# A change to a kernel

A Trainium2 kernel in raw Bass. Each change is traced through the code before it is run; then its result is given, and at the end why.

## The inputs

From the reference program:

~~~python
kernel_name = 'mk_hybrid_d1_jaxref_r4_f16a58'
~~~

The reference program's inputs, by name, type and shape:

~~~text
L0_attn_a_x: float32 [1, 2048, 512]
L0_attn_a_Wq: float32 [384, 512]
L0_attn_a_Wk: float32 [384, 512]
L0_attn_a_Wv: float32 [768, 512]
L0_attn_a_Wa: float32 [6, 512]
L0_attn_a_Wb: float32 [6, 512]
L0_attn_a_A_log: float32 [6]
L0_attn_a_dt_bias: float32 [6]
L0_attn_a_conv_q_w: float32 [384, 1, 4]
L0_attn_a_conv_k_w: float32 [384, 1, 4]
L0_attn_a_conv_v_w: float32 [768, 1, 4]
L0_attn_a_Wg: float32 [768, 512]
L0_attn_a_norm_w: float32 [128]
L0_attn_a_Wo: float32 [512, 768]
L0_attn_b_nu_log: float32 [64]
L0_attn_b_theta_log: float32 [64]
L0_attn_b_B_re: float32 [64, 512]
L0_attn_b_B_im: float32 [64, 512]
L0_attn_b_C_re: float32 [512, 64]
L0_attn_b_C_im: float32 [512, 64]
L0_attn_b_D: float32 [512]
L0_ffn_gate_w: float32 [32, 512]
L0_ffn_gate_bias: float32 [32]
L0_ffn_w1: float32 [32, 512, 256]
L0_ffn_w2: float32 [32, 256, 512]
L0_ffn_w3: float32 [32, 512, 256]
L0_ffn_shared_gate: float32 [512, 512]
L0_ffn_shared_up: float32 [512, 512]
L0_ffn_shared_down: float32 [512, 512]
~~~

## The kernel

This version passes the check below. Parts that the changes do not touch are left out, as marked.

~~~python
from contextlib import ExitStack
import numpy as np
import concourse.bass as bass
from concourse import mybir
F32 = mybir.dt.float32
F32R = mybir.dt.float32r
U32 = mybir.dt.uint32
ALU = mybir.AluOpType
ACT = mybir.ActivationFunctionType
AX = mybir.AxisListType
T = 2048
D = 512
NT = 16
H = 6
DK = 64
E = 32
TB = 256
# ... lines 18 to 20 left out
C_ID, C_TRI, C_STRI = 0, 128, 256
# ... lines 22 to 28 left out
BK, RG, NP = 32, 4, 96
# ... lines 30 to 59 left out
    def at(self, name, i):
        return self.sem, self.by * (i * len(self.names) + self.names.index(name) + 1) if i >= 0 else 0
    def did(self, name, i):
        self.n += self.by
        assert (self.sem, self.n) == self.at(name, i), (name, i)
        return self.sem, self.by
# ... lines 66 to 69 left out
        self.engine, self.seen = engine, {}
    def wait_ge(self, sem, value):
        if value > self.seen.get(sem, 0):
            self.engine.wait_ge(sem, value)
            self.seen[sem] = value
def program(nc, a, out):
    ctx = ExitStack()
    with ctx:
# ... lines 78 to 81 left out
        def steps(name, what, by=1):
            return Steps(sem(name), what, by)
        def sb(name, shape, dt=F32, c=ctx):
            return c.enter_context(nc.sbuf_tensor(name, shape, dt))
        PS = ctx.enter_context(nc.psum_tensor("PS", [128, 8, 512], F32))
        X = sb("X", [128, NT, D])
        CON = sb("CON", [128, C_N])
        ones = sb("ones", [128, 128])
        ident = CON[:, C_ID:C_ID + 128]
# ... lines 91 to 106 left out
        att = ExitStack()
        W = sb("W", [128, 4, 2304], c=att)
        WO = sb("WO", [128, H, D], c=att)
        WAB = sb("WAB", [128, 4, 12], c=att)
        CW = sb("CW", [128, 12, 4], c=att)
        SM = sb("SM", [128, 16], c=att)
# ... lines 113 to 119 stand in the diff
        cacc = sb("cacc", [128, 2, 2, TB], c=att)
        th = sb("th", [128, 2, TB], c=att)
        sq = sb("sq", [128, 6, TB], c=att)
        rn = sb("rn", [128, NT, 12], c=att)
        za = sb("za", [128, NT, H], c=att)
# ... lines 125 to 133 left out
        eC = sb("eC", [128, NT, 3], c=att)
        nb = sb("nb", [128, NT, H], c=att)
        kh = sb("kh", [128, 3, 2, DK], c=att)
        kd = sb("kd", [128, 2, 3, 2, DK], c=att)
        khT = sb("khT", [128, 2, 3, 128], c=att)
        V = sb("V", [128, 3, H, 128], c=att)
        Dm = sb("Dm", [128, H, 128], c=att)
# ... lines 141 to 149 left out
        S = sb("S", [128, 2, 3, 128], c=att)
        o = sb("o", [128, H, 128], c=att)
        gs = sb("gs", [128, H, 128], c=att)
# ... lines 153 to 157 left out
        d_w = [sem(f"d_w{i}") for i in range(3)]
        d_ls, d_ti = sem("d_ls"), steps("d_ti", "in", 16)
        d_tb = [steps(f"d_tb{j}", "out", 16) for j in range(2)]
# ... lines 161 to 166 left out
        A_XN = steps("a_xn", "xb0 xb1 be z1 z2 z3")
        P_GG = steps("p_gg", "G")
        V_GG = steps("v_gg", "G dG0 neG dG")
        A_GG = steps("a_gg", "eC eG dG")
        P_PROJ = steps("p_proj", "pair")
        A_PROJ = steps("a_proj", "raw cacc th")
        G_PROJ = steps("g_proj", "head halo")
        V_PROJ = steps("v_proj", "a0 b0 a1 b1 a2 b2 act")
        A_NRM = steps("a_nrm", "sq rn")
        P_NRM = steps("p_nrm", "ss")
# ... lines 177 to 183 stand in the diff
        G_SOL = steps("g_sol", " ".join(f"{x}{s}" for s in range(BK - 1) for x in "ma"))
# ... lines 185 to 191 stand in the diff
        A_WO = steps("a_wo", "wo")
        A_TAB = steps("a_tab", "th e1 e2 ln x1 x2 sq")
        V_TAB = steps("v_tab", "sp m1 m2 m3 c4 t1 t2 t3 t4 t5 t6 u")
        V_ROT = steps("v_rot", "a w0 w1 b w2 w3 c w4 w5")
        A_ROT = steps("a_rot", "s1 s0")
        def cols(x, h):
            return x[:, h * 128:h * 128 + 128]
        def grp(x, gr):
            return x[:, 3 * gr:3 * gr + 3, :].rearrange("p h n -> p (h n)")
# ... lines 201 to 204 left out
        def beats(track):
            xn, proj, prep, solve, outp, extra = track
            for s in range(NT + 5):
                for b in range(BEATS):
# ... lines 209 to 216 left out
                    if s % 2 == 0 and s < NT:
                        xn(s // 2, b)
# ... lines 219 to 225 stand in the diff
            e.dma_start(SM[:, :], a["small"]).then_inc(d_sm, 16)
            e.dma_start(WAB[:, :, :], a["wab"].rearrange("(c p) n -> p c n", p=128)).then_inc(d_wab, 16)
            e.dma_start(CW[:, :, :], a["convw"].rearrange("(c p) n -> p c n", p=128)).then_inc(d_cw, 16)
            w.wait_ge(d_x[0], 16)
            for j in range(3):
                e.dma_start(W[:, :, 768 * j:768 * j + 768], wv[:, :, 768 * j:768 * j + 768]).then_inc(d_w[j], 16)
                w.wait_ge(d_w[j], 16)
            e.dma_start(WO[:, :, :], a["wo"].rearrange("(c p) n -> p c n", p=128)).then_inc(d_wo, 16)
# ... lines 234 to 236 left out
            for ch in range(NT):
# ... lines 238 to 246 left out
                e.dma_start(uu[0:NP, :, :], a["unit"].rearrange("p (i t) -> p i t", t=BK)).then_inc(*d_ui.did("in", ch))
# ... lines 248 to 252 left out
                w.wait_ge(*V_SOL.at("W1", ch - 1))
                for k in range(4):
# ... lines 255 to 280 stand in the diff
                        c, v = 3 * half + p, at.index(b)
# ... lines 282 to 294 stand in the diff
                    w.wait_ge(*bank7[0])
                    gf = g[:, two(B), :].rearrange("p i h -> p (i h)")
                    e.matmul(PS[:, 7, 0:12], triu, gf, start=True, stop=True)
                    e.matmul(PS[:, 7, 16:28], ones[:, :], gf, start=True, stop=True).then_inc(*P_GG.did("G", B))
                    bank7[0] = A_GG.at("eC", B)
                if half == 1 and b == 4:
                    w.wait_ge(*A_NRM.at("sq", B))
                    w.wait_ge(*bank7[0])
# ... lines 303 to 305 left out
                            ins = e.matmul(PS[:, 7, o0:o0 + 4:3], sq[:, j, cl * 128:cl * 128 + 128], CON[:, C_BONE:C_BONE + 2], start=True, stop=True)
                    ins.then_inc(*P_NRM.did("ss", B))
# ... lines 308 to 326 stand in the diff
                    for h in range(H):
# ... lines 328 to 339 stand in the diff
                            r = slice(64 * gr, 64 * gr + 64)
                            ins = e.matmul(cols(PS[:, 3 + gr, :], j), khT[r, ch % 2, j, :], khT[r, ch % 2, j, :], start=True, stop=True)
                    ins.then_inc(*P_PREP.did("kk", ch))
                if b == 12:
                    w.wait_ge(*V_PREP.at("N1", ch))
                    for j in range(3):
                        for gr in range(2):
                            r = slice(64 * gr, 64 * gr + 64)
                            ins = e.matmul(cols(PS[:, 3 + gr, :], j), khT[r, ch % 2, j, :], qb[r, q3, j, cs], start=True, stop=True)
                    ins.then_inc(*P_PREP.did("kq", ch))
# ... lines 350 to 373 stand in the diff
                        ins.then_inc(*P_SOL.did(f"f{gr}", ch))
            def outp(ch, b):
                s2, f2, q3, x3, cs = ch % 3, ch % 2, ch // 2 % 3, ch // 2 % 3, span(ch)
                So, Y = S[:, ch % 2, :, :], V[:, s2, :, :]
                if b == 0:
                    w.wait_ge(*A_PREP.at("khT", ch))
                    w.wait_ge(*G_INI.at("S", 0))
                    w.wait_ge(*V_OUT.at("S", ch - 1))
                    w.wait_ge(*A_OUT.at("oT1", ch - 1))
                    w.wait_ge(*V_OUT.at("x", ch - 1))
                    for j in range(3):
                        for gr in range(2):
                            r = slice(64 * gr, 64 * gr + 64)
                            ins = e.matmul(cols(PS[:, 5 + gr, :], j), khT[r, ch % 2, j, :], So[r, j, :], start=True, stop=True)
                    ins.then_inc(*P_OUT.did("kS", ch))
                if b == 1:
                    w.wait_ge(*V_OUT.at("X", ch))
                    for gr in range(2):
                        w.wait_ge(*V_SOL.at(f"f{gr}", ch))
                        for h in range(3 * gr, 3 * gr + 3):
                            ins = e.matmul(cols(PS[:, 5 + gr, :], h % 3), Rf[:, f2, h, :], Y[:, h, :], start=True, stop=True)
# ... lines 395 to 412 stand in the diff
                        w.wait_ge(*V_OUT.at(f"o{gr}", ch))
# ... lines 414 to 427 stand in the diff
                            ins = e.transpose(cols(PS[:, 5 + gr, :], h % 3), o[:, h, :], ident)
                        ins.then_inc(*P_OUT.did(f"oT{gr}", ch))
                if 12 <= b < 15:
                    if b == 12:
                        w.wait_ge(*A_WO.at("wo", 0))
                        w.wait_ge(*A_OUT.at("oT0", ch))
                    if b == 13:
                        w.wait_ge(*A_OUT.at("oT1", ch))
                    for h in (2 * (b - 12), 2 * (b - 12) + 1):
                        if h == 3:
                            w.wait_ge(*A_OUT.at("oT1", ch))
                        ins = e.matmul(PS[:, 5, :], gs[:, h, :], WO[:, h, :], start=h == 0, stop=h == 5)
                    if b == 14:
                        ins.then_inc(*P_OUT.did("wo", ch))
            beats((xn, proj, prep, solve, outp, idle))
        def act_attention(e, w):
            e.dma_start(LS[:, 0:2], a["lsm"]).then_inc(d_ls, 16)
# ... lines 445 to 460 stand in the diff
                    e.activation(s2, z2, ACT.Abs).then_inc(*A_XN.did("z1", B))
                    w.wait_ge(*A_XN.at("z1", B))
                    e.activation(s2, s2, ACT.Exp, scale=-1.0).then_inc(*A_XN.did("z2", B))
                    w.wait_ge(*A_XN.at("z2", B))
                    e.activation(s2, s2, ACT.Ln, bias=1.0).then_inc(*A_XN.did("z3", B))
            def proj(B, half, b):
                for p, at in enumerate(PAIRS):
# ... lines 468 to 474 stand in the diff
                        w.wait_ge(*G_PROJ.at("halo", n - 1))
                        e.activation(raw[:, :, 3:3 + TB], pair, ACT.Copy).then_inc(*A_PROJ.did("raw", n))
                        w.wait_ge(*V_PROJ.at("act", n - 2))
                        for v in range(2):
                            ins = e.activation(cacc[:, n % 2, v, :], pair[:, v, :], ACT.Copy, scale=CW[:, 2 * c + v, 3:4])
                        ins.then_inc(*A_PROJ.did("cacc", n))
# ... lines 481 to 484 left out
                if half == 0 and b == 5:
                    Cp = PS[:, 7, 16:28].rearrange("p (i h) -> p i h", h=H)
                    tt = two(B)
                    w.wait_ge(*V_GG.at("dG0", B))
                    e.activation(eC[0:64, tt, :], Cp[0:64, :, 0:3], ACT.Exp)
                    e.activation(eC[64:128, tt, :], Cp[64:128, :, 3:6], ACT.Exp).then_inc(*A_GG.did("eC", B))
                    e.activation(eG[:, tt, :], G[:, tt, :], ACT.Exp).then_inc(*A_GG.did("eG", B))
                    e.activation(dG[:, tt, :], dG[:, tt, :], ACT.Exp).then_inc(*A_GG.did("dG", B))
                if half == 1 and b == 1:
# ... lines 494 to 500 stand in the diff
                    w.wait_ge(*V_NRM.at("ss", B))
# ... lines 502 to 522 stand in the diff
            def outp(ch, b):
                Y = V[:, ch % 3, :, :]
                if b == 0 and ch == 0:
                    w.wait_ge(d_wo, 16)
                    w.wait_ge(d_sm, 16)
                    e.activation(WO[:, :, :], WO[:, :, :], ACT.Copy, scale=SM[:, 12:13]).then_inc(*A_WO.did("wo", 0))
                if b == 1:
                    for gr in range(2):
                        w.wait_ge(*P_OUT.at(f"Y{gr}", ch))
# ... lines 532 to 544 stand in the diff
                if b == 11:
                    w.wait_ge(*V_OUT.at("ss", ch))
                    for gr in range(2):
                        w.wait_ge(*P_OUT.at(f"oT{gr}", ch))
                        e.activation(grp(gs, gr), PS[:, 5 + gr, 0:384], ACT.Copy).then_inc(*A_OUT.did(f"oT{gr}", ch))
            def tables(s, b):
# ... lines 551 to 573 left out
                if n < 4 and b in (11, 13):
                    j = (13 - b) // 2
                    dst = (gs, o)[j][:, 0:4, :].rearrange("p h n -> p (h n)")
# ... lines 577 to 582 left out
        def dve_attention(e, w):
            w.wait_ge(d_con, 16)
            e.tensor_copy(trr[:, :], triu).then_inc(*V_INI.did("trr", 0))
            def xn(B, b):
                tt = two(B)
                if b == 0:
# ... lines 589 to 591 left out
                    for u in range(2):
                        w.wait_ge(*V_XN.at(f"st{u}", B))
# ... lines 594 to 611 stand in the diff
                    e.reciprocal(beta[:, tt, :], beta[:, tt, :]).then_inc(*V_XN.did("b2", B))
                    w.wait_ge(*V_XN.at("b2", B))
                    e.tensor_scalar(nb[:, tt, :], beta[:, tt, :], -1.0, None, ALU.mult).then_inc(*V_XN.did("nb", B))
                    w.wait_ge(*A_XN.at("z3", B))
                    e.scalar_tensor_tensor(sp[:, tt, :], z2, 0.0, sp[:, tt, :], ALU.max, ALU.add).then_inc(*V_XN.did("sp", B))
# ... lines 617 to 623 left out
            def proj(B, half, b):
                tt = two(B)
                for p, at in enumerate(PAIRS):
                    c = 3 * half + p
                    n = 6 * B + c
                    if b == at[1] + 2:
                        w.wait_ge(*A_PROJ.at("cacc", n))
                        w.wait_ge(*G_PROJ.at("head", n))
                        for j in range(3):
                            for v in range(2):
                                if j:
                                    w.wait_ge(*V_PROJ.at(f"{'ab'[v]}{j - 1}", n))
                                e.scalar_tensor_tensor(cacc[:, n % 2, v, :], raw[:, v, j:j + TB], CW[:, 2 * c + v, j:j + 1], cacc[:, n % 2, v, :], ALU.mult, ALU.add).then_inc(*V_PROJ.did(f"{'ab'[v]}{j}", n))
                    if b == at[1] + 4:
# ... lines 638 to 650 stand in the diff
                    Gp = PS[:, 7, 0:12].rearrange("p (i h) -> p i h", h=H)
                    Cp = PS[:, 7, 16:28].rearrange("p (i h) -> p i h", h=H)
                    w.wait_ge(*P_GG.at("G", B))
                    e.tensor_copy(G[:, tt, :], Gp).then_inc(*V_GG.did("G", B))
                    w.wait_ge(*V_GG.at("G", B))
                    e.tensor_tensor(dG[:, tt, :], Cp, G[:, tt, :], ALU.subtract).then_inc(*V_GG.did("dG0", B))
                if half == 0 and b == 6:
# ... lines 658 to 660 left out
                    e.tensor_tensor(dG[:, tt, :], dG[:, tt, :], beta[:, tt, :], ALU.mult).then_inc(*V_GG.did("dG", B))
                if half == 1 and b == 5:
                    w.wait_ge(*P_NRM.at("ss", B))
                    e.tensor_scalar(rn[:, tt, :].rearrange("p i n -> p (i n)"), PS[:, 7, 0:24], 4e-6, None, ALU.add).then_inc(*V_NRM.did("ss", B))
                if half == 1 and b == 7:
                    w.wait_ge(*A_NRM.at("rn", B))
# ... lines 667 to 680 stand in the diff
                        ins = e.tensor_scalar(Dm[:, h, :], cols(PS[:, 3 + h // 3, :], h % 3), G[:, ch, h:h + 1], 0.0, ALU.subtract, ALU.min)
                    ins.then_inc(*V_PREP.did("D0", ch))
                if b == 8:
                    w.wait_ge(*A_PREP.at("D", ch))
                    w.wait_ge(*V_XN.at("nb", B))
# ... lines 686 to 692 stand in the diff
                    w.wait_ge(*P_SOL.at("k1", ch - 2))
                    for gr in range(2):
                        e.tensor_tensor(grp(NTm[:, n2, :, :], gr), PS[:, 3 + gr, 0:384], grp(Dm, gr), ALU.mult).then_inc(*V_PREP.did(f"N{gr}", ch))
                if b == 12:
                    w.wait_ge(*P_PREP.at("kq", ch))
                    w.wait_ge(*P_OUT.at("PY1", ch - 2))
                    for gr in range(2):
# ... lines 700 to 720 stand in the diff
                        e.tensor_tensor(x, pb, x, ALU.add).then_inc(*V_SOL.did(f"f{gr}", ch))
            def outp(ch, b):
                B, s2 = ch // 2, ch % 3
                Y = V[:, s2, :, :]
                So, Sn = S[:, ch % 2, :, :], S[:, (ch + 1) % 2, :, :]
                if b == 0:
                    w.wait_ge(*P_OUT.at("kS", ch))
                    w.wait_ge(*V_GG.at("neG", B))
                    w.wait_ge(*A_PREP.at("V", ch))
                    for h in range(H):
                        ins = e.scalar_tensor_tensor(Y[:, h, :], cols(PS[:, 5 + h // 3, :], h % 3), neG[:, ch, h:h + 1], Y[:, h, :], ALU.mult, ALU.add)
                    ins.then_inc(*V_OUT.did("X", ch))
                if b == 2:
                    w.wait_ge(*P_OUT.at("S", ch))
                    w.wait_ge(*A_GG.at("eC", B))
# ... lines 736 to 744 stand in the diff
                    if ch == 0:
                        w.wait_ge(*d_tb[0].at("out", 3))
                    for gr in range(2):
                        e.tensor_tensor(o[:, 3 * gr:3 * gr + 3, :], PS[:, 5 + gr, 0:384].rearrange("p (h n) -> p h n", n=128),
                                        eG[:, ch, 3 * gr:3 * gr + 3].unsqueeze(2).to_broadcast([128, 3, 128]), ALU.mult).then_inc(*V_OUT.did(f"o{gr}", ch))
                if b == 4:
                    for gr in range(2):
# ... lines 752 to 762 stand in the diff
                    w.wait_ge(*V_NRM.at("rn", B))
                    e.tensor_scalar(qs[:, :], rn[:, ch, 0:6], 0.125, None, ALU.mult).then_inc(*V_OUT.did("qs", ch))
                if b == 9:
                    w.wait_ge(*A_OUT.at("sq", ch))
                    w.wait_ge(*V_OUT.at("n1", ch - 1))
                    e.tensor_reduce(ms[:, :], gs[:, :, :], AX.X, ALU.add).then_inc(*V_OUT.did("ss", ch))
                    w.wait_ge(*V_OUT.at("ss", ch))
                    e.scalar_tensor_tensor(ms[:, :], ms[:, :], 1.0 / 128, qs[:, :], ALU.mult, ALU.mult).then_inc(*V_OUT.did("ms0", ch))
                    w.wait_ge(*V_OUT.at("ms0", ch))
                    e.tensor_tensor(ms[:, :], ms[:, :], qs[:, :], ALU.mult).then_inc(*V_OUT.did("ms1", ch))
                    w.wait_ge(*V_OUT.at("ms1", ch))
                    e.tensor_scalar(ms[:, :], ms[:, :], 4e-5, None, ALU.add).then_inc(*V_OUT.did("ms2", ch))
                if b == 10:
# ... lines 776 to 784 stand in the diff
                    e.bn_aggr(bmv[:, ch, :], bst[:, ch, :]).then_inc(*V_OUT.did("ag", ch))
            def tables(s, b):
# ... lines 787 to 815 left out
                xb = XB[:, 2, :, :].rearrange("p k n -> p (k n)")
# ... lines 817 to 838 left out
        def pool_attention(e, w):
# ... lines 840 to 850 left out
            def proj(B, half, b):
                for p, at in enumerate(PAIRS):
# ... lines 853 to 859 left out
                    if b == at[1] + 1:
                        w.wait_ge(*A_PROJ.at("raw", n))
                        w.wait_ge(*G_PROJ.at("head", n))
                        e.tensor_copy(halo[:, 2 * c:2 * c + 2, :], raw[:, :, TB:TB + 3]).then_inc(*G_PROJ.did("halo", n))
            def prep(ch, b):
                if b == 4:
                    w.wait_ge(*V_PREP.at("kh", ch))
# ... lines 867 to 881 stand in the diff
                        w.wait_ge(*d_nn.at("3", ch))
                        w.wait_ge(*d_ui.at("in", ch))
                    else:
                        w.wait_ge(*G_SOL.at(f"a{s - 1}", ch))
                    e.tensor_tensor(t, uu[0:NP, 0:r, s:s + 1].to_broadcast([NP, r, c]), nn[0:NP, s:s + 1, s + 1:BK].to_broadcast([NP, r, c]), ALU.mult).then_inc(*G_SOL.did(f"m{s}", ch))
# ... lines 887 to 894 stand in the diff
                    e.tensor_tensor(ms[:, :], ms[:, :], pw[:, 0:6], ALU.pow).then_inc(*G_OUT.did("pow", ch))
                    w.wait_ge(*G_OUT.at("pow", ch))
                    w.wait_ge(*V_OUT.at("qs", ch))
                    e.tensor_tensor(ms[:, :], ms[:, :], qs[:, :], ALU.mult).then_inc(*G_OUT.did("ms", ch))
            beats((xn, proj, prep, solve, outp, idle))
        def attention_done(w):
            w.wait_ge(*P_OUT.at("wo", NT - 1))
# ... lines 902 to 1101 left out
        def pe_mixture(e, w, m):
# ... lines 1103 to 1121 left out
            def shared(r, b):
                n = r % 4
                if b < 8:
                    f, j = b // 2, b % 2
                    bank = 4 + 2 * (f % 2) + j
# ... lines 1127 to 1166 left out
            def back(n, b):
# ... lines 1168 to 1178 left out
                if 3 <= b < 7:
                    j = b - 3
                    bank, lt = 1 + 2 * (j % 2), slice(j * 128, j * 128 + 128)
# ... lines 1182 to 1200 left out
            def hidden(m, x):
                y = m * E + x
                bank = 2 + x % 2
# ... lines 1204 to 1278 left out
        def dve_mixture(e, w, m):
# ... lines 1280 to 1293 left out
            def shared(r, b):
                if 2 <= b <= 8 and b % 2 == 0:
                    f = b // 2 - 1
                    s, pg, pu = sth[:, f % 2, :], PS[:, 4 + 2 * (f % 2), :], PS[:, 5 + 2 * (f % 2), :]
# ... lines 1298 to 1318 left out
                    e.tensor_scalar(sc[:, :, :], sc[:, :, :], 1.0, None, ALU.add).then_inc(*V_GT.did("s1", m))
# ... lines 1320 to 1322 left out
                    e.tensor_tensor(sbi[:, :, :], sc[:, :, :], GB[:, :].unsqueeze(1).to_broadcast([128, NT, E]), ALU.add).then_inc(*V_GT.did("sb", m))
# ... lines 1324 to 1332 left out
                    e.tensor_tensor(gsum[:, :, :], m8[:, :, :, 0], m8[:, :, :, 1], ALU.add).then_inc(*V_GT.did("gs", m))
# ... lines 1334 to 1469 left out
            def hidden(m, x):
                y = m * E + x
                s, bank = eth[:, x % 2, :], 2 + x % 2
# ... lines 1473 to 1591 left out
~~~

## The check

Each version is built for the chip and then run in the instruction-level simulator with its race detector on. The run must end, and the outputs must be finite and agree with the reference within bounds. A version can fail by a data race, a semaphore race, a deadlock, NaN or inf, wrong values, a read of memory that it has not written, or a refusal by the build. The simulator fills memory that was never written with NaN and refuses most reads of bytes that still belong to an earlier tile.

## Change 1, to the kernel above

~~~diff
--- before.py
+++ after.py
@@ -113,7 +113,8 @@
         trr = sb("trr", [128, 128], F32R, c=att)
         xnt = sb("xnt", [128, D], c=att)
         XB = sb("XB", [128, 3, 4, TB], c=att)
-        kv = sb("kv", [128, 2, 9, TB], c=att)
+        kc = sb("kc", [128, 2, 3, TB], c=att)
+        vc = sb("vc", [128, 6, TB], c=att)
         qb = sb("qb", [128, 3, 3, TB], c=att)
         raw = sb("raw", [128, 2, 3 + TB], c=att)
         halo = sb("halo", [128, 12, 3], c=att)
@@ -177,7 +178,7 @@
         V_NRM = steps("v_nrm", "ss rn")
         P_PREP = steps("p_prep", "kT vT D khT kk kq")
         V_PREP = steps("v_prep", "kh D0 D N0 N1 P")
-        A_PREP = steps("a_prep", "V khT D")
+        A_PREP = steps("a_prep", "V D khT")
         G_PREP = steps("g_prep", "kd N0 N1")
         d_nw, d_nn, d_uw, d_ud = (steps(n, "0 1 2 3", 16) for n in ("d_nw", "d_nn", "d_uw", "d_ud"))
         d_ui = steps("d_ui", "in", 16)
@@ -185,7 +186,7 @@
         P_SOL = steps("p_sol", "k0 k1 v0 v1 w0 w1 f0 f1")
         V_SOL = steps("v_sol", "T K0 K1 W0 W1 f0 f1")
         A_SOL = steps("a_sol", "w0 w1")
-        P_OUT = steps("p_out", "kS Y0 Y1 S qS PY0 PY1 g0 g1 oT0 oT1 wo")
+        P_OUT = steps("p_out", "kS Y0 Y1 S qS g0 PY0 PY1 g1 oT0 oT1 wo")
         V_OUT = steps("v_out", "X S o0 o1 o2 o3 s0 m0 s1 m1 qs ss ms0 ms1 ms2 n0 n1 x st ag")
         A_OUT = steps("a_out", "Y0 Y1 g0 g1 sq oT0 oT1")
         G_OUT = steps("g_out", "pow ms")
@@ -219,7 +220,8 @@
                     extra(s, b)
         def idle(*_):
             pass
-        PAIRS = ((1, 2), (7, 8), (10, 11))
+        PAIRS = ((0, 1), (6, 7), (9, 10))
+        PBANK = (7, 7, 2)
         def sp_attention(e, w):
             e.dma_start(CON[:, :], a["consts"]).then_inc(d_con, 16)
             e.dma_start(X[:, 0:4, :], xv[:, 0:4, :]).then_inc(d_x[0], 16)
@@ -255,26 +257,26 @@
                     r = slice(BK * k, BK * k + BK)
                     e.dma_start(Ud[r, :, r], ubd[k].rearrange("h i g t -> (i g) h t")).then_inc(*d_ud.did(str(k), ch))
         def pe_attention(e, w):
-            bank7 = [A_XN.at("xb0", -1)]
+            bank7, bank2 = [A_XN.at("xb0", -1)], [A_XN.at("xb0", -1)]
             def xn(B, b):
-                if b in (6, 12):
-                    u = b // 12
+                if b in (6, 8):
+                    u = b // 8
                     w.wait_ge(d_con, 16)
                     w.wait_ge(*V_XN.at(f"xn{u}", B))
-                    w.wait_ge(*bank7[0])
+                    w.wait_ge(*bank2[0])
                     for k in range(4):
-                        ins = e.transpose(cols(PS[:, 7, :], k), cols(xnt, k), ident)
+                        ins = e.transpose(cols(PS[:, 2, :], k), cols(xnt, k), ident)
                     ins.then_inc(*P_XN.did(f"xt{u}", B))
-                    bank7[0] = A_XN.at(f"xb{u}", B)
-                if b == 14:
+                    bank2[0] = A_XN.at(f"xb{u}", B)
+                if b == 12:
                     w.wait_ge(d_wab, 16)
                     w.wait_ge(*A_XN.at("xb1", B))
-                    w.wait_ge(*bank7[0])
+                    w.wait_ge(*bank2[0])
                     for u in range(2):
                         for k in range(4):
-                            ins = e.matmul(PS[:, 7, u * 12:u * 12 + 12], XB[:, B % 3, k, u * 128:u * 128 + 128], WAB[:, k, :], start=k == 0, stop=k == 3)
+                            ins = e.matmul(PS[:, 2, u * 12:u * 12 + 12], XB[:, B % 3, k, u * 128:u * 128 + 128], WAB[:, k, :], start=k == 0, stop=k == 3)
                     ins.then_inc(*P_XN.did("ab", B))
-                    bank7[0] = A_XN.at("be", B)
+                    bank2[0] = A_XN.at("be", B)
             def proj(B, half, b):
                 for p, at in enumerate(PAIRS):
                     if b in at:
@@ -282,13 +284,14 @@
                         ct = 2 * c + v
                         w.wait_ge(d_w[ct // 6], 16)
                         w.wait_ge(*A_XN.at("xb1", B))
+                        held = bank2 if PBANK[p] == 2 else bank7
                         if v == 0:
-                            w.wait_ge(*bank7[0])
+                            w.wait_ge(*held[0])
                         for k in range(4):
-                            ins = e.matmul(PS[:, 7, v * TB:v * TB + TB], W[:, k, ct * 128:ct * 128 + 128], XB[:, B % 3, k, :], start=k == 0, stop=k == 3)
+                            ins = e.matmul(PS[:, PBANK[p], v * TB:v * TB + TB], W[:, k, ct * 128:ct * 128 + 128], XB[:, B % 3, k, :], start=k == 0, stop=k == 3)
                         if v == 1:
                             ins.then_inc(*P_PROJ.did("pair", 6 * B + c))
-                            bank7[0] = A_PROJ.at("cacc", 6 * B + c)
+                            held[0] = A_PROJ.at("cacc", 6 * B + c)
                 if half == 0 and b == 4:
                     w.wait_ge(*G_INI.at("ones", 0))
                     w.wait_ge(*V_XN.at("g", B))
@@ -308,19 +311,19 @@
                     bank7[0] = V_NRM.at("ss", B)
             def prep(ch, b):
                 k2, cs, s2, q3 = ch // 2 % 2, span(ch), ch % 3, ch // 2 % 3
-                if b == 0:
+                if b == 2:
                     w.wait_ge(*V_PROJ.at("act", 6 * (ch // 2) + 5))
                     w.wait_ge(*V_PREP.at("P", ch - 1))
                     for j in range(3):
-                        ins = e.transpose(cols(PS[:, 3, :], j), kv[:, k2, j, cs], ident)
+                        ins = e.transpose(cols(PS[:, 3, :], j), kc[:, k2, j, cs], ident)
                     ins.then_inc(*P_PREP.did("kT", ch))
-                if b == 2:
+                if b == 4:
                     w.wait_ge(*V_PREP.at("kh", ch))
                     for gr in range(2):
                         for j in range(3):
-                            ins = e.transpose(cols(PS[:, 3 + gr, :], j), kv[:, k2, 3 + 3 * gr + j, cs], ident)
+                            ins = e.transpose(cols(PS[:, 3 + gr, :], j), vc[:, 3 * gr + j, cs], ident)
                     ins.then_inc(*P_PREP.did("vT", ch))
-                if b == 4:
+                if b == 6:
                     w.wait_ge(*V_XN.at("gh1", ch // 2))
                     w.wait_ge(*V_INI.at("trr", 0))
                     w.wait_ge(*A_PREP.at("V", ch))
@@ -328,12 +331,12 @@
                         for p in range(2):
                             ins = e.matmul(cols(PS[:, 3 + h // 3, :], h % 3), gh[:, p, ch, h:h + 1].to_broadcast([128, 128]), trr[:, :], start=p == 0, stop=p == 1)
                     ins.then_inc(*P_PREP.did("D", ch))
-                if b == 6:
+                if b == 8:
                     w.wait_ge(*V_PREP.at("D0", ch))
                     for j in range(3):
                         ins = e.transpose(cols(PS[:, 3, :], j), kh[:, j, :, :].rearrange("p g d -> p (g d)"), ident)
                     ins.then_inc(*P_PREP.did("khT", ch))
-                if b == 9:
+                if b == 10:
                     w.wait_ge(*A_PREP.at("khT", ch))
                     for j in range(3):
                         for gr in range(2):
@@ -350,24 +353,24 @@
             def solve(ch, b):
                 for gr in range(2):
                     heads = range(3 * gr, 3 * gr + 3)
-                    if b == 9:
+                    if b == 11:
                         w.wait_ge(*V_SOL.at("T", ch))
                         w.wait_ge(*G_PREP.at(f"N{gr}", ch))
                         w.wait_ge(*V_SOL.at(f"f{gr}", ch - 1))
                         for h in heads:
                             ins = e.matmul(cols(PS[:, gr, :], h % 3), NTm[:, ch % 2, h, :], Td[:, h, :], start=True, stop=True)
                         ins.then_inc(*P_SOL.did(f"k{gr}", ch))
-                    if b == 10:
+                    if b == 12:
                         w.wait_ge(*V_SOL.at(f"K{gr}", ch))
                         for h in heads:
                             ins = e.matmul(cols(PS[:, gr, :], h % 3), KT[:, h, :], Ud[:, h, :], start=True, stop=True)
                         ins.then_inc(*P_SOL.did(f"v{gr}", ch))
-                    if b == 11:
+                    if b == 13:
                         w.wait_ge(*V_SOL.at(f"W{gr}", ch))
                         for h in heads:
                             ins = e.matmul(cols(PS[:, gr, :], h % 3), KT[:, h, :], Rf[:, ch % 2, h, :], start=True, stop=True)
                         ins.then_inc(*P_SOL.did(f"w{gr}", ch))
-                    if b == 12:
+                    if b == 14:
                         w.wait_ge(*A_SOL.at(f"w{gr}", ch))
                         for h in heads:
                             ins = e.matmul(cols(PS[:, gr, :], h % 3), KT[:, h, :], Td[:, h, :], start=True, stop=True)
@@ -395,18 +398,28 @@
                         ins.then_inc(*P_OUT.did(f"Y{gr}", ch))
                 if b == 2:
                     w.wait_ge(*G_PREP.at("kd", ch))
+                    w.wait_ge(*bank2[0])
                     for gr in range(2):
                         w.wait_ge(*A_OUT.at(f"Y{gr}", ch))
                         for j in range(3):
-                            ins = e.matmul(PS[64 * gr:64 * gr + 64, 5, j * 128:j * 128 + 128], kd[:, ch % 2, j, gr, :], Y[:, 3 * gr + j, :], start=True, stop=True)
+                            ins = e.matmul(PS[64 * gr:64 * gr + 64, 2, j * 128:j * 128 + 128], kd[:, ch % 2, j, gr, :], Y[:, 3 * gr + j, :], start=True, stop=True)
                     ins.then_inc(*P_OUT.did("S", ch))
-                if b == 3:
-                    w.wait_ge(*V_OUT.at("S", ch))
+                    bank2[0] = V_OUT.at("S", ch)
                     for j in range(3):
                         for gr in range(2):
                             r = slice(64 * gr, 64 * gr + 64)
                             ins = e.matmul(cols(PS[:, 5 + gr, :], j), qb[r, q3, j, cs], So[r, j, :], start=True, stop=True)
                     ins.then_inc(*P_OUT.did("qS", ch))
+                if b in (3, 5):
+                    gr = b // 5
+                    bank = 2 + 3 * gr
+                    w.wait_ge(d_w[2], 16)
+                    w.wait_ge(*(V_OUT.at("o2", ch) if gr else bank2[0]))
+                    for k in range(4):
+                        ins = e.matmul(PS[:, bank, 0:384], XB[:, x3, k, cs], W[:, k, 1536 + 384 * gr:1920 + 384 * gr], start=k == 0, stop=k == 3)
+                    ins.then_inc(*P_OUT.did(f"g{gr}", ch))
+                    if gr == 0:
+                        bank2[0] = V_OUT.at("s0", ch)
                 if b == 4:
                     w.wait_ge(*V_PREP.at("P", ch))
                     for gr in range(2):
@@ -414,14 +427,8 @@
                         for h in range(3 * gr, 3 * gr + 3):
                             ins = e.matmul(cols(PS[:, 5 + gr, :], h % 3), P[:, ch % 2, h, :], Y[:, h, :], start=True, stop=True)
                         ins.then_inc(*P_OUT.did(f"PY{gr}", ch))
-                if b in (5, 6):
-                    gr = b - 5
-                    w.wait_ge(d_w[2], 16)
-                    w.wait_ge(*V_OUT.at(f"o{2 + gr}", ch))
-                    for k in range(4):
-                        ins = e.matmul(PS[:, 5 + gr, 0:384], XB[:, x3, k, cs], W[:, k, 1536 + 384 * gr:1920 + 384 * gr], start=k == 0, stop=k == 3)
-                    ins.then_inc(*P_OUT.did(f"g{gr}", ch))
                 if b == 11:
+                    w.wait_ge(*V_OUT.at("s1", ch))
                     for gr in range(2):
                         w.wait_ge(*V_OUT.at(f"n{gr}", ch))
                         for h in range(3 * gr, 3 * gr + 3):
@@ -445,16 +452,16 @@
             w.wait_ge(d_sm, 16)
             e.activation(ea[:, :], SM[:, H:2 * H], ACT.Exp).then_inc(*A_INI.did("ea", 0))
             def xn(B, b):
-                if b in (6, 12):
-                    u = b // 12
+                if b in (6, 8):
+                    u = b // 8
                     w.wait_ge(*P_XN.at(f"xt{u}", B))
                     w.wait_ge(*P_PROJ.at("pair", 6 * (B - 3) + 5))
                     w.wait_ge(*P_OUT.at("g1", 2 * (B - 3) + 1))
                     if B == 2:
                         w.wait_ge(*A_ROT.at("s0", 3))
-                    e.activation(XB[:, B % 3, :, u * 128:u * 128 + 128], PS[:, 7, :].rearrange("p (k n) -> p k n", k=4), ACT.Copy).then_inc(*A_XN.did(f"xb{u}", B))
-                if b == 15:
-                    ab = PS[:, 7, 0:24].rearrange("p (i n) -> p i n", n=12)
+                    e.activation(XB[:, B % 3, :, u * 128:u * 128 + 128], PS[:, 2, :].rearrange("p (k n) -> p k n", k=4), ACT.Copy).then_inc(*A_XN.did(f"xb{u}", B))
+                if b == 13:
+                    ab = PS[:, 2, 0:24].rearrange("p (i n) -> p i n", n=12)
                     z2, s2 = za[:, two(B), :], sp[:, two(B), :]
                     w.wait_ge(*V_XN.at("za", B))
                     e.activation(beta[:, two(B), :], ab[:, :, H:12], ACT.Exp, scale=-1.0).then_inc(*A_XN.did("be", B))
@@ -468,7 +475,7 @@
                     c = 3 * half + p
                     n = 6 * B + c
                     if b == at[1] + 1:
-                        pair = PS[:, 7, :].rearrange("p (c n) -> p c n", c=2)
+                        pair = PS[:, PBANK[p], :].rearrange("p (c n) -> p c n", c=2)
                         w.wait_ge(d_cw, 16)
                         w.wait_ge(*P_PROJ.at("pair", n))
                         w.wait_ge(*V_PROJ.at("b2", n - 1))
@@ -494,7 +501,7 @@
                     w.wait_ge(*V_PROJ.at("act", 6 * B + 2))
                     w.wait_ge(*P_NRM.at("ss", B - 1))
                     for j in range(6):
-                        src = qb[:, B % 3, j, :] if j < 3 else kv[:, B % 2, j - 3, :]
+                        src = qb[:, B % 3, j, :] if j < 3 else kc[:, B % 2, j - 3, :]
                         ins = e.activation(sq[:, j, :], src, ACT.Square)
                     ins.then_inc(*A_NRM.did("sq", B))
                 if half == 1 and b == 6:
@@ -502,21 +509,21 @@
                     e.activation(rn[:, two(B), :], rn[:, two(B), :], ACT.Sqrt).then_inc(*A_NRM.did("rn", B))
             def prep(ch, b):
                 s2 = ch % 3
-                if b == 2:
+                if b == 4:
                     w.wait_ge(*P_PREP.at("vT", ch))
                     w.wait_ge(*P_OUT.at("PY1", ch - 3))
                     for gr in range(2):
                         ins = e.activation(grp(V[:, s2, :, :], gr), PS[:, 3 + gr, 0:384], ACT.Copy, scale=0.5)
                     ins.then_inc(*A_PREP.did("V", ch))
-                if b == 6:
+                if b == 7:
+                    w.wait_ge(*V_PREP.at("D0", ch))
+                    e.activation(Dm[:, :, :], Dm[:, :, :], ACT.Exp).then_inc(*A_PREP.did("D", ch))
+                if b == 8:
                     w.wait_ge(*P_PREP.at("khT", ch))
                     w.wait_ge(*P_OUT.at("kS", ch - 2))
                     e.activation(khT[:, ch % 2, :, :], PS[:, 3, 0:384].rearrange("p (j n) -> p j n", n=128), ACT.Copy).then_inc(*A_PREP.did("khT", ch))
-                if b == 7:
-                    w.wait_ge(*V_PREP.at("D0", ch))
-                    e.activation(Dm[:, :, :], Dm[:, :, :], ACT.Exp).then_inc(*A_PREP.did("D", ch))
             def solve(ch, b):
-                if b == 11:
+                if b == 13:
                     for gr in range(2):
                         w.wait_ge(*P_SOL.at(f"w{gr}", ch))
                         e.activation(grp(Td, gr), PS[:, gr, 0:384], ACT.Copy).then_inc(*A_SOL.did(f"w{gr}", ch))
@@ -532,13 +539,13 @@
                         if gr == 0:
                             w.wait_ge(*P_OUT.at("Y1", ch))
                         e.activation(grp(Y, gr), PS[:, 5 + gr, 0:384], ACT.Copy).then_inc(*A_OUT.did(f"Y{gr}", ch))
-                if b in (5, 6):
-                    gr = b - 5
+                if b in (4, 6):
+                    gr = b // 6
                     w.wait_ge(*P_OUT.at(f"g{gr}", ch))
                     w.wait_ge(*P_OUT.at("wo", ch - 1))
                     if ch == 0:
                         w.wait_ge(*d_tb[1].at("out", 3))
-                    e.activation(grp(gs, gr), PS[:, 5 + gr, 0:384], ACT.Tanh, scale=0.5).then_inc(*A_OUT.did(f"g{gr}", ch))
+                    e.activation(grp(gs, gr), PS[:, 2 + 3 * gr, 0:384], ACT.Tanh, scale=0.5).then_inc(*A_OUT.did(f"g{gr}", ch))
                 if b == 8:
                     w.wait_ge(*V_OUT.at("m1", ch))
                     e.activation(gs[:, :, :], o[:, :, :], ACT.Square).then_inc(*A_OUT.did("sq", ch))
@@ -594,18 +601,20 @@
                         e.bn_aggr(bmv[:, 2 * B + u, :], bst[:, 2 * B + u, :]).then_inc(*V_XN.did(f"ag{u}", B))
                     w.wait_ge(*V_XN.at("ag1", B))
                     e.tensor_scalar(rstd[:, tt], bmv[:, tt, 1], 1e-5, None, ALU.add).then_inc(*V_XN.did("var", B))
-                if b in (5, 11):
-                    u = b // 11
+                if b in (4, 7):
+                    u = b // 7
                     i = 2 * B + u
                     w.wait_ge(*G_XN.at("rstd", B))
                     w.wait_ge(*(P_XN.at("xt0", B) if u else P_XN.at("xt1", B - 1)))
                     e.tensor_scalar(xnt[:, :], X[:, i, :], bmv[:, i, 0:1], rstd[:, i:i + 1], ALU.subtract, ALU.mult).then_inc(*V_XN.did(f"xn{u}", B))
-                if b == 15:
-                    ab = PS[:, 7, 0:24].rearrange("p (i n) -> p i n", n=12)
+                if b == 13:
+                    ab = PS[:, 2, 0:24].rearrange("p (i n) -> p i n", n=12)
                     w.wait_ge(*P_XN.at("ab", B))
                     w.wait_ge(d_sm, 16)
                     z2 = za[:, tt, :]
                     e.tensor_tensor(z2, ab[:, :, 0:H], SM[:, 0:H].unsqueeze(1).to_broadcast([128, 2, H]), ALU.add).then_inc(*V_XN.did("za", B))
+                if b == 14:
+                    z2 = za[:, tt, :]
                     w.wait_ge(*A_XN.at("be", B))
                     e.tensor_scalar(beta[:, tt, :], beta[:, tt, :], 1.0, None, ALU.add).then_inc(*V_XN.did("b1", B))
                     w.wait_ge(*V_XN.at("b1", B))
@@ -638,13 +647,13 @@
                         w.wait_ge(*A_PROJ.at("th", n))
                         if c < 2:
                             w.wait_ge(*P_OUT.at("qS", 2 * (B - 3) + 1))
-                        else:
-                            w.wait_ge(*P_PREP.at("vT", 2 * (B - 2) + 1))
+                        if 0 < c < 3:
+                            w.wait_ge(*P_PREP.at("kT", 2 * (B - 2) + 1))
+                        if c >= 3:
+                            w.wait_ge(*P_PREP.at("vT", 2 * (B - 1) + 1))
                         for v in range(2):
                             ct = 2 * c + v
-                            if ct == 3:
-                                w.wait_ge(*P_PREP.at("vT", 2 * (B - 2) + 1))
-                            dst = qb[:, B % 3, ct, :] if ct < 3 else kv[:, B % 2, ct - 3, :]
+                            dst = qb[:, B % 3, ct, :] if ct < 3 else kc[:, B % 2, ct - 3, :] if ct < 6 else vc[:, ct - 6, :]
                             ins = e.scalar_tensor_tensor(dst, th[:, v, :], 1.0, cacc[:, n % 2, v, :], ALU.add, ALU.mult)
                         ins.then_inc(*V_PROJ.did("act", n))
                 if half == 0 and b == 5:
@@ -667,14 +676,14 @@
                     e.reciprocal(rn[:, tt, :], rn[:, tt, :]).then_inc(*V_NRM.did("rn", B))
             def prep(ch, b):
                 B, s2, n2 = ch // 2, ch % 3, ch % 2
-                if b == 0:
+                if b == 2:
                     w.wait_ge(*P_PREP.at("kT", ch))
                     w.wait_ge(*V_NRM.at("rn", B))
                     w.wait_ge(*P_PREP.at("khT", ch - 1))
                     w.wait_ge(*G_PREP.at("kd", ch - 1))
                     e.tensor_tensor(kh[:, :, :, :], PS[:, 3, 0:384].rearrange("p (j g d) -> p j g d", d=DK, g=2),
                                     rn[:, ch, 6:12].rearrange("p (g j) -> p j g", g=2).unsqueeze(3).to_broadcast([128, 3, 2, DK]), ALU.mult).then_inc(*V_PREP.did("kh", ch))
-                if b == 4:
+                if b == 6:
                     w.wait_ge(*P_PREP.at("D", ch))
                     w.wait_ge(*V_GG.at("G", B))
                     for h in range(H):
@@ -686,7 +695,7 @@
                     for h in range(H):
                         ins = e.scalar_tensor_tensor(Dm[:, h, :], Dm[:, h, :], nb[:, ch, h:h + 1], triu, ALU.mult, ALU.mult)
                     ins.then_inc(*V_PREP.did("D", ch))
-                if b == 9:
+                if b == 10:
                     w.wait_ge(*P_PREP.at("kk", ch))
                     w.wait_ge(*V_PREP.at("D", ch))
                     w.wait_ge(*d_nn.at("3", ch - 2))
@@ -700,21 +709,21 @@
                         ins = e.tensor_tensor(grp(P[:, ch % 2, :, :], gr), PS[:, 3 + gr, 0:384], grp(Dm, gr), ALU.mult)
                     ins.then_inc(*V_PREP.did("P", ch))
             def solve(ch, b):
-                if b == 8:
+                if b == 10:
                     w.wait_ge(*d_ud.at("3", ch))
                     w.wait_ge(*P_SOL.at("f1", ch - 1))
                     e.transpose(Td[:, :, :].rearrange("p h n -> p (h n)"), Ud[:, :, :].rearrange("p h n -> p (h n)")).then_inc(*V_SOL.did("T", ch))
                 for gr in range(2):
                     pb = PS[:, gr, 0:384]
                     hs = slice(3 * gr, 3 * gr + 3)
-                    if b == 9:
+                    if b == 11:
                         w.wait_ge(*P_SOL.at(f"k{gr}", ch))
                         e.tensor_tensor(KT[:, hs, :], ident.unsqueeze(1).to_broadcast([128, 3, 128]), pb.rearrange("p (h n) -> p h n", n=128), ALU.add).then_inc(*V_SOL.did(f"K{gr}", ch))
-                    if b == 10:
+                    if b == 12:
                         w.wait_ge(*P_SOL.at(f"v{gr}", ch))
                         w.wait_ge(*P_OUT.at("Y1", ch - 2))
                         e.tensor_tensor(grp(Rf[:, ch % 2, :, :], gr), pb, grp(Ud, gr), ALU.add).then_inc(*V_SOL.did(f"W{gr}", ch))
-                    if b == 12:
+                    if b == 14:
                         w.wait_ge(*P_SOL.at(f"f{gr}", ch))
                         x = grp(Rf[:, ch % 2, :, :], gr)
                         w.wait_ge(*V_SOL.at(f"W{gr}", ch))
@@ -736,9 +745,8 @@
                     w.wait_ge(*V_OUT.at("S", ch - 1))
                     w.wait_ge(*P_OUT.at("qS", ch - 1))
                     for j in range(3):
-                        ins = e.scalar_tensor_tensor(Sn[:, j, :], So[:, j, :], eC[:, ch, j:j + 1], PS[:, 5, j * 128:j * 128 + 128], ALU.mult, ALU.add)
+                        ins = e.scalar_tensor_tensor(Sn[:, j, :], So[:, j, :], eC[:, ch, j:j + 1], PS[:, 2, j * 128:j * 128 + 128], ALU.mult, ALU.add)
                     ins.then_inc(*V_OUT.did("S", ch))
-                if b == 3:
                     w.wait_ge(*P_OUT.at("qS", ch))
                     w.wait_ge(*A_GG.at("eG", B))
                     w.wait_ge(*P_OUT.at("oT1", ch - 1))
@@ -752,11 +760,13 @@
                         w.wait_ge(*P_OUT.at(f"PY{gr}", ch))
                         w.wait_ge(*V_OUT.at(f"o{gr}", ch))
                         e.tensor_tensor(grp(o, gr), grp(o, gr), PS[:, 5 + gr, 0:384], ALU.subtract).then_inc(*V_OUT.did(f"o{2 + gr}", ch))
-                if b in (6, 7):
-                    gr = b - 6
+                if b in (5, 7):
+                    gr = b // 7
+                    pg = PS[:, 2 + 3 * gr, 0:384]
                     w.wait_ge(*A_OUT.at(f"g{gr}", ch))
-                    e.scalar_tensor_tensor(grp(gs, gr), grp(gs, gr), 1.0, PS[:, 5 + gr, 0:384], ALU.add, ALU.mult).then_inc(*V_OUT.did(f"s{gr}", ch))
+                    e.scalar_tensor_tensor(grp(gs, gr), grp(gs, gr), 1.0, pg, ALU.add, ALU.mult).then_inc(*V_OUT.did(f"s{gr}", ch))
                     w.wait_ge(*V_OUT.at(f"s{gr}", ch))
+                    w.wait_ge(*V_OUT.at(f"o{2 + gr}", ch))
                     e.tensor_tensor(grp(o, gr), grp(o, gr), grp(gs, gr), ALU.mult).then_inc(*V_OUT.did(f"m{gr}", ch))
                 if b == 8:
                     w.wait_ge(*G_OUT.at("ms", ch - 1))
@@ -776,9 +786,10 @@
                     w.wait_ge(*G_OUT.at("ms", ch))
                     for gr in range(2):
                         e.tensor_tensor(o[:, 3 * gr:3 * gr + 3, :], o[:, 3 * gr:3 * gr + 3, :], ms[:, 3 * gr:3 * gr + 3].unsqueeze(2).to_broadcast([128, 3, 128]), ALU.mult).then_inc(*V_OUT.did(f"n{gr}", ch))
-                if b == 15:
+                if b == 14:
                     w.wait_ge(*P_OUT.at("wo", ch))
                     e.tensor_tensor(X[:, ch, :], X[:, ch, :], PS[:, 5, :], ALU.add).then_inc(*V_OUT.did("x", ch))
+                if b == 15:
                     w.wait_ge(*V_OUT.at("x", ch))
                     e.bn_stats(bst[:, ch, :], X[:, ch, :]).then_inc(*V_OUT.did("st", ch))
                     w.wait_ge(*V_OUT.at("st", ch))
@@ -867,15 +878,15 @@
                     w.wait_ge(*V_GG.at("dG", ch // 2))
                     w.wait_ge(*P_OUT.at("S", ch - 2))
                     e.tensor_tensor(kd[:, ch % 2, :, :, :], kh[:, :, :, :], dG[:, ch, :].rearrange("p (g j) -> p j g", g=2).unsqueeze(3).to_broadcast([128, 3, 2, DK]), ALU.mult).then_inc(*G_PREP.did("kd", ch))
-                if b == 9:
+                if b == 10:
                     for gr in range(2):
                         w.wait_ge(*V_PREP.at(f"N{gr}", ch))
                         x = NTm[:, ch % 2, 3 * gr:3 * gr + 3, :]
                         e.affine_select(out=x, in_=x, compare_op=ALU.not_equal, fill=-1.0, base=0, pattern=[[0, 3], [-1, 128]], channel_multiplier=1).then_inc(*G_PREP.did(f"N{gr}", ch))
-                if b >= 13:
-                    substitute(ch, b - 13)
+                if b >= 14:
+                    substitute(ch, b - 14)
             def substitute(ch, i):
-                for s in range((BK - 1) * i // 9, (BK - 1) * (i + 1) // 9):
+                for s in range((BK - 1) * i // 10, (BK - 1) * (i + 1) // 10):
                     r, c = s // RG + 1, BK - 1 - s
                     t = ut[0:NP, 0:r * c].rearrange("p (r c) -> p r c", c=c)
                     if s == 0:
@@ -887,8 +898,8 @@
                     w.wait_ge(*G_SOL.at(f"m{s}", ch))
                     e.tensor_tensor(uu[0:NP, 0:r, s + 1:BK], uu[0:NP, 0:r, s + 1:BK], t, ALU.add).then_inc(*G_SOL.did(f"a{s}", ch))
             def solve(ch, b):
-                if b < 6:
-                    substitute(ch, 3 + b)
+                if b < 8:
+                    substitute(ch, 2 + b)
             def outp(ch, b):
                 if b == 9:
                     w.wait_ge(*V_OUT.at("ms2", ch))
~~~

### Trace

1. Hunks in order.
   - `kv` [2,9,TB] becomes `kc` [2,3,TB] plus a single-copy `vc` [6,TB].
   - `A_PREP` is reordered to "V D khT", and `P_OUT` now has g0 before PY0.
   - PAIRS becomes ((0,1),(6,7),(9,10)), and PBANK is (7,7,2).
   - PE xn moves to bank 2 at beats 6, 8 and 12, with a `bank2` holder.
   - PE prep moves to 2, 4, 6, 8, 10, and solve to 11..14.
   - PE outp puts S in bank 2, qS in beat 2, g0 in bank 2 at 3, and g1 in bank 5 at 5. oT also waits for s1.
   - ACT xn, proj, sq, prep, solve and tanh follow.
   - DVE xn (4, 7, 13, 14), act waits, prep, solve, S, o, s/m and x follow.
   - Pool substitution becomes ten parts.

2. Space: `kv` was 2*9*256*4 = 18432 bytes per partition. `kc` and `vc` are 6144 each, 12288 together, so the total shrinks.

3. Step counters. `did` asserts issue order per name.
   - PE outp: kS, Y0, Y1 (beats 0, 1), S, qS (2), g0 (3), PY0, PY1 (4), g1 (5), oT (11), wo (14). This equals the new `P_OUT`.
   - ACT prep: V (4), D (7), khT (8) equals "V D khT".
   - DVE outp: X, S, o0, o1, o2, o3, s0 m0 (5), s1 m1 (7), qs, ss..., n, x (14), st, ag (15). This matches.
   - DVE proj: p0 3/5, p1 9/11, p2 12/14. Each act precedes the next pair's a0.
   - The xn and solve orders, and the other prep orders, are unchanged. The `head` beat is in left-out lines.

4. Slots. The dispatch lines are left out. `range(NT + 5)` and the waits fit xn(B) at s=2B, proj(B,half) at 2B+1+half, prep(ch) at ch+3, solve at ch+4 and outp at ch+5. This layout is an inference.

5. Is single-copy `vc` overwritten early? Writers are c>=3, ct 6..11, index 0..5. They wait `P_PREP.at("vT", 2 * (B - 1) + 1)`. For B=0 the index is -1, value 0. For B=1 it is vT(1), the last read of block 0. For B=7 it is vT(13). Readers index `3 * gr + j`, 0..5, after kT waited for act 6B+5.

6. Can that wait deadlock? vT(2B-1) is at slot 2B+2, PE beat 4, and act c=3 is in the same slot at DVE beat 5. vT needs kh, at DVE beat 2, which needs rn(B-1) from slot 2B. The writer stands after everything vT needs, so no cycle forms.

7. `kc`: ct 3, 4, 5 come from c=1, 2, and `0 < c < 3` waits kT(2B-3). ACT's sq also reads kc[B-2]. Is it covered now that vT is gone? kT(2B-3) waits `V_PREP.at("P", ch - 1)`, P(2B-4). That lies behind kh(2B-4) on DVE, which waited V_NRM rn(B-2). rn waited A_NRM rn, which follows V ss, P ss and A sq. The chain covers sq. `qb` keeps its qS wait for c<2, that is ct 0..2.

8. Bank 2 in one slot, by PE beat:
   - S (2) waits the old holder.
   - g0 (3) waits V S.
   - xt0 (6) waits s0; xt1 (8) waits xb0.
   - pair p2 (9, 10) waits xb1; ab (12) waits cacc.
   - The next S waits be.

   Does each holder cover every reader? Tanh g0 on ACT reads the bank before s0, and s0 waits for it. Raw is read on ACT before cacc. ab is read by DVE za, and ACT be waits `V_XN.at("za", B)`, so be implies za. No other bank 2 user falls between pair halves v=0 and v=1. In slots without xn, pair p2 waits s0 directly.

9. Bank 7: pair p0 (0, 1), G or ss (4), pair p1 (6, 7). Pair p1 waits eC, which waited dG0 and therefore both DVE reads, or waits V ss. The next p0 waits cacc. No pair is split.

10. Banks 5 and 6 after qS lost its V S wait. S left bank 5, so the remaining reader is ACT Y0, Y1. Both waits stand in the loop before the qS matmuls: `w.wait_ge(*A_OUT.at(f"Y{gr}", ch))`. PY waits o{gr}. g1 in bank 5 waits o2, the reader of PY0. s1 reads bank 5, and oT0 waits s1. Bank 6's last reader o3 precedes m1 and so n1. wo waits oT0; the next kS waits x.

11. State: V S reads bank 2 after P S, and writes S[(ch+1)%2] after qS(ch-1). qS(ch) reads the other half, as kS did, already ordered by V S(ch-1). The partition-offset output in two 64-row halves keeps its shape, only the bank differs.

12. `o` and `gs`: m0 needs o2. The new `V_OUT.at(f"o{2 + gr}", ch)` names that, but the wait just before it, `V_OUT.at(f"s{gr}", ch)`, has a higher count of the same semaphore and already supplies it. Tanh g0 writes gs one beat earlier but still waits wo(ch-1). o0 keeps its oT1(ch-1) wait and, for ch 0, the d_tb wait.

13. `A_PREP` order: khT now comes after D. kk waits khT and so frees bank 3; bank 4's D was read by D0, which khT's transpose waited for. DVE D waits A D, issued at beat 7 on D0 from beat 6. kT(ch+1) waits P(ch). All of these hold.

14. Cycle hunt by beat, using cross-engine waits.
    - Beat 5: ACT eC waits DVE dG0 of the same beat, and DVE waits only ACT beat 4.
    - Beat 6: xt0 needs xn0 (4) and s0 (5). xb0 needs g1(2B-5), which is in this same slot at PE beat 5, before xt0.
    - Beat 7: xn1 needs xt0.
    - Beat 13: ACT be waits za, which waits ab (12).
    - Beat 14: f needs A w (13), and x needs wo, itself on ACT copies from 11.

    The DVE wait on rstd at beat 4 instead of 5 depends on a left-out Pool line; it needs `var`, issued earlier on DVE. Pool's kd at beat 4 needs kh (2) and S (2), so nothing printed closes a loop.

15. Substitution: prep beats 14, 15 give i=0, 1 and solve beats 0..7 give 2..9. The bounds 31*i//10 tile 0..31 without a gap. The first step waits d_nn and d_ui. T at beat 10 waits d_ud(ch). N0(ch) waits k1(ch-2), one slot earlier. KT, Td and Rf keep their waits, all shifted by two beats together.

16. XB: g0 and g1 read XB[x3]. xb0(B) waits g1(2B-5), later on PE than g0, so both reads are covered. XB[:,2] scratch is guarded by `A_ROT.at("s0", 3)` before xb0(2), hence also before xb1. Other table code is left out.

17. Weighing: no printed line shows an uncovered access or a cycle. The riskiest new access is the act write into single-copy `vc`, closed by the vT(2(B-1)+1) wait. Next is bank 2 sharing, closed by the holder chain. The remaining risk is in hidden Pool beats. The version is forecast to pass.

Verdict before the run: it passes the check (chance of passing: 86 in 100).

### Result

The version failed with a data race.

~~~text
RaceCondition: Single-core race (core 0)
WRITE(gs) without proper synchronization with prior op READ(gs) that updates d_tb0 to 64, but this WRITE only waited on d_tb0 >= 48. The prior op is SDMA packets on HWDGE queue of Activation (qActDynamicHW) engines 0,1,2,3,4,5,6,7,8,9,10,11,12,13,14,15 (#12 on engine 0).
Prior Instruction I-931 : ACT DMACopy wait:S[a_rot]>=8 out=[dt.float32@rot_set+1536:[[2048, 128], [1, 512]]] in=[dt.float32@gs_set:[[768, 128], [1, 512]]] queue=qActDynamicHW mode=Copy oob_is_err=True cce_op=AluOpType.bypass single_packet=False ant_dge_precooked=True  update:S[d_tb0]+=16
Current Instruction I-998 : ACT Activation wait:S[d_tb1]>=64 out=[dt.float32@gs_set:[[768, 128], [1, 384]]] in=[dt.float32@PS_set+1024:[[4096, 128], [1, 384]], 0, 0.5, 0] func=ActivationFunctionType.Tanh  update:S[a_out]++1
~~~

## Trying a fix

I-998 is the first `Tanh` of `outp` on ACT, writing half of `gs` for ch 0. It waited `d_tb1>=64`, but I-931, the table DMA that reads `gs`, raises `d_tb0` to 64, and only 48 of that was known to the writer. Before the change, `g0` on PE waited `V_OUT.at("o2", ch)`; o2 follows o0, and DVE waits `d_tb[0].at("out", 3)`, which is 64, before o0. ACT inherited that wait through `P_OUT` g0. The change moved `g0` to bank 2 and ahead of PY0, and made it wait `bank2[0]`, the state update S, so the inherited wait is gone; step 12 checked only wo(ch-1) and o0. ACT must wait for 64 on `d_tb0` itself before the tanh. Restoring o2 on g0 would undo the early gate. DVE's first write of `o` still has its own wait.

~~~diff
--- before.py
+++ after.py
@@ -545,4 +545,5 @@
                     w.wait_ge(*P_OUT.at("wo", ch - 1))
                     if ch == 0:
+                        w.wait_ge(*d_tb[0].at("out", 3))
                         w.wait_ge(*d_tb[1].at("out", 3))
                     e.activation(grp(gs, gr), PS[:, 2 + 3 * gr, 0:384], ACT.Tanh, scale=0.5).then_inc(*A_OUT.did(f"g{gr}", ch))
~~~

With the added wait the first `gs` write follows completion of the DMA that reads `gs`. The DMA I-931 was issued earlier on ACT and needs only `a_rot>=8`, so the new wait should not close a cycle. No count, step order or allocation changes. The g1 tanh comes later on the same engine and is covered too. The remaining risk is a second fault hidden by this stop, most likely where left-out table or Pool lines meet the moved beats. Chance of passing: 85 in 100.

The patched version passed the check.

The run confirms the cure for `gs`; the patched version was not run on a chip. The kept `d_tb[1]` wait guards no buffer of this `Tanh`. "step 12 checked only wo(ch-1) and o0" is false: it also checked m0's `o2` wait. DVE's first write of `o` does keep a wait, but for `d_tb[0]`, the semaphore of the `gs` copy. The lines that issue the two copies are left out; the message gives the semaphore of the `gs` copy only.

## Why change 1 failed

The rule is that a write must be ordered after the reads of a DMA that reads the buffer. A wait for the full completion count of that DMA gives this order, and so can a wait for a later DMA on the same rings. Before the change, the `Tanh` had that order only by way of DVE's wait before `o0`, although its direct wait named the other copy's semaphore.

ACT issues both operations, but by the Trainium skill's DMA page only the full completion increment shows that a DMA is finished. A chip therefore has the same unguarded overwrite and could send wrong table data to `rot_set`.

The trace in hindsight. Step 12 stopped short: "Tanh g0 writes gs one beat earlier but still waits wo(ch-1). o0 keeps its oT1(ch-1) wait and, for ch 0, the d_tb wait." For chunk 0 `at` with index -1 gives value 0, so the wo wait orders nothing. The d_tb wait that the step names stands before `o0`, which no longer comes before the `Tanh`, and the step did not ask which wait now guards `gs` there. The printed `dst = (gs, o)[j]` pairs `gs` with 0, as the message confirms, and likely `o` with 1, opposite to both waits.

The wait on `o` can still hold indirectly. At beat 11 `j` is 1 and at beat 13 it is 0, so the copy of `o` is likely issued first on the same queue. Within one ring a later packet's write comes after an earlier packet's read, so `d_tb0` at 64 then covers both reads if both copies use the same rings. The reverse does not follow: `d_tb1` at 64 says nothing of the later `gs` copy.

Step 10 went through the banks after the moved matmuls but did not list what g0 lost with its `o2` wait. Step 17's "no printed line shows an uncovered access" is false for the same reason. The patched version keeps g0 early and gives its `Tanh` the missing wait directly.

To carry over. When a moved matmul drops a wait, follow that wait back through the other engines and list every buffer it ordered, including first-trip DMA reads of reused scratch. For each DMA semaphore that is waited on, check which buffers its count covers, directly or by the order within the rings.
